# A change to a kernel

A Trainium2 kernel in Tile for eight cores. Each change is traced through the code before it is run; then its result is given, and at the end why.

## The reference

~~~python
import numpy as np
import jax
import jax.numpy as jnp
def _softmax(x, axis=-1):
    return jax.nn.softmax(x, axis=axis)
def _gelu(x):
    return jax.nn.gelu(x, approximate=True)
def _silu(x):
    return jax.nn.silu(x)
def _sigmoid(x):
    return jax.nn.sigmoid(x)
def _layernorm(x, axis=-1, eps=1e-05):
    m = jnp.mean(x, axis=axis, keepdims=True)
    v = jnp.var(x, axis=axis, keepdims=True)
    return (x - m) / jnp.sqrt(v + eps)
def _scatter_add(tgt, idx, src, axis=0):
    return tgt.at[idx].add(src)
def _segment_sum(src, seg, n):
    return jax.ops.segment_sum(src, seg, n)
kernel_name = 'mk_rec_standalone_d1_rec_r8_17ae1a'
def setup_float32(seed: int=0):
    np.random.seed(seed)
    _w = jnp.asarray
    def _rec_inputs():
        import jax
        import jax.numpy as jnp
        _rk = jax.random.key(0)
        r_x = -0.000104943 + 0.999951 * jax.random.normal(jax.random.fold_in(_rk, 1), (1024, 24, 1024), jnp.float32)
        return r_x
    r_x = _rec_inputs()
    def _L0_rec_setup():
        import jax, jax.numpy as jnp
        import numpy as np
        B = 1024
        T = 24
        S = 1024
        key = jax.random.key(0)
        k1, k2, k3, k4, k5 = jax.random.split(key, 5)
        x = jax.random.normal(k1, (B, T, S), dtype=jnp.float32)
        W1 = jax.random.normal(k2, (S, T), dtype=jnp.float32) * (1.0 / np.sqrt(T))
        b1 = jax.random.normal(k3, (S,), dtype=jnp.float32) * 0.01
        W2 = jax.random.normal(k4, (S, S), dtype=jnp.float32) * (1.0 / np.sqrt(S))
        b2 = jax.random.normal(k5, (S,), dtype=jnp.float32) * 0.01
        return {'x': x, 'W1': W1, 'b1': b1, 'W2': W2, 'b2': b2}
    _L0_rec_all = _L0_rec_setup()
    _L0_rec_in = {k: v for k, v in _L0_rec_all.items() if k in ('W1', 'b1', 'W2', 'b2')}
    del _L0_rec_all
    return {'r_x': r_x, 'L0_rec_W1': _L0_rec_in['W1'], 'L0_rec_b1': _L0_rec_in['b1'], 'L0_rec_W2': _L0_rec_in['W2'], 'L0_rec_b2': _L0_rec_in['b2']}
def reference_float32(r_x, L0_rec_W1, L0_rec_b1, L0_rec_W2, L0_rec_b2):
    import jax
    import jax.numpy as jnp
    def _L0_rec_ref(x, W1, b1, W2, b2):
        import jax, jax.numpy as jnp
        import numpy as np
        B = 1024
        T = 24
        S = 1024
        h = jax.nn.sigmoid(jnp.einsum('bts,st->bs', x, W1) + b1)
        return h @ W2.T + b2
    y = _L0_rec_ref(r_x, L0_rec_W1, L0_rec_b1, L0_rec_W2, L0_rec_b2)
    return y
_drawn_inputs = setup_float32
def setup_float32(seed=0):
    import zlib
    import numpy as np
    out = dict(_drawn_inputs(seed))
    spreads = {}
    factors = {'L0_rec_b1': 8.0, 'L0_rec_b2': 3.149}
    for name, (base, spread) in spreads.items():
        noise = np.random.default_rng([zlib.crc32(name.encode()), seed]).standard_normal(out[name].shape)
        drawn = base * np.exp(spread * noise) if base else spread * noise
        out[name] = jnp.asarray(drawn.astype(out[name].dtype))
    for name, factor in factors.items():
        out[name] = (out[name] * factor).astype(out[name].dtype)
    return out
def setup_inputs():
    return {k: jnp.asarray(v).astype(jnp.bfloat16) for k, v in setup_float32(0).items()}
def reference(**inputs):
    out = reference_float32(**{k: v.astype(jnp.float32) for k, v in inputs.items()})
    return jax.tree.map(lambda v: v.astype(jnp.bfloat16), out)
~~~

## The kernel

This version passes the check below.

~~~python
from concourse import bass, mybir
from concourse.libnrt import (
    PhysicalAddress,
    get_dma_mask_from_physical,
    logical_to_physical_core_id,
)
from concourse.masks import make_identity
DT = mybir.dt.bfloat16
F32 = mybir.dt.float32
ALU = mybir.AluOpType
ACTF = mybir.ActivationFunctionType
T, S, O = 24, 512, 1024
G, RB = 8, 32
TJ = 4
TH = T // TJ
NC_S = S // 128
NQ = 4
OQ = O // NQ
def input_shard_spec():
    return {
        "r_x": (("core_a", "core_b"), None, "hbm"),
        "L0_rec_W1": ("hbm", None),
        "L0_rec_b1": ("hbm",),
        "L0_rec_W2": (None, "hbm"),
    }
def kernel(tc, ins, outs):
    nc = tc.nc
    x, W1, b1, W2, b2 = (ins[k] for k in ("r_x", "L0_rec_W1", "L0_rec_b1", "L0_rec_W2", "L0_rec_b2"))
    out = outs[0]
    pid = nc.partition_id()
    with (
        tc.sbuf_pool(name="const", bufs=1) as cp,
        tc.sbuf_pool(name="xs", bufs=3) as xp,
        tc.sbuf_pool(name="work", bufs=2) as wp,
        tc.psum_pool(name="psw", bufs=2) as psw,
        tc.psum_pool(name="psz", bufs=2) as psz,
        tc.psum_pool(name="psy", bufs=2) as psy,
    ):
        w1s = cp.tile([128, NC_S, T], DT, name="w1s")
        b1s = cp.tile([NC_S, 128], DT, name="b1s")
        b2s = cp.tile([1, O], DT, name="b2s")
        w2s = cp.tile([128, 8, S], DT, name="w2s")
        nc.sync.dma_start(out=w1s[:], in_=W1[:, :].rearrange("(c p) t -> p c t", p=128))
        nc.scalar.dma_start(out=b1s[:], in_=b1[:].rearrange("(c p) -> c p", p=128))
        nc.scalar.dma_start(out=b2s[:], in_=b2[:].rearrange("(a o) -> a o", a=1))
        ident = cp.tile([128, 128], DT, name="ident")
        make_identity(nc, ident[:])
        mask = cp.tile([128, RB], DT, name="mask")
        nc.vector.memset(mask[:], 1.0)
        nc.gpsimd.affine_select(out=mask[:], in_=mask[:], compare_op=ALU.is_ge, fill=0.0, base=0,
                                pattern=[[-TJ, RB]], channel_multiplier=1)
        nc.gpsimd.affine_select(out=mask[:], in_=mask[:], compare_op=ALU.is_ge, fill=0.0, base=TJ - 1,
                                pattern=[[TJ, RB]], channel_multiplier=-1)
        sel = cp.tile([NC_S, NC_S, RB], DT, name="sel")
        nc.vector.memset(sel[:], 1.0)
        nc.gpsimd.affine_select(out=sel[:], in_=sel[:], compare_op=ALU.is_equal, fill=0.0, base=0,
                                pattern=[[-1, NC_S], [0, RB]], channel_multiplier=1)
        half = cp.tile([1, RB], DT, name="half")
        nc.vector.memset(half[:], 0.5)
        w1r = cp.tile([128, TH, S], DT, name="w1r")
        rep = cp.tile([T, TH, RB, TJ], DT, name="rep")
        nc.vector.memset(rep[:], 1.0)
        nc.gpsimd.affine_select(out=rep[:], in_=rep[:], compare_op=ALU.is_equal, fill=0.0, base=0,
                                pattern=[[-1, TH], [0, RB], [-TH, TJ]], channel_multiplier=1)
        pt1 = psw.tile([T, S], DT, name="pt")
        for c in range(NC_S):
            nc.tensor.transpose(pt1[:, c * 128:(c + 1) * 128], w1s[:, c, :], ident[:])
        w1t = cp.tile([T, S], DT, name="w1t")
        nc.scalar.copy(w1t[:], pt1[:])
        for th in range(TH):
            pw = psw.tile([128, S], F32, name="pw")
            nc.tensor.matmul(pw[:], lhsT=rep[:, th].rearrange("t b j -> t (b j)"), rhs=w1t[:], start=True, stop=True)
            if th % 2:
                nc.scalar.copy(w1r[:, th, :], pw[:])
            else:
                nc.vector.tensor_copy(w1r[:, th, :], pw[:])
        xs = x[:, :, :].rearrange("(g b) (j h) s -> g (b j) h s", b=RB, h=TH)
        w2t = cp.tile([128, NC_S, O], DT, name="w2t")
        ysb = cp.tile([128, G, OQ], DT, name="ysb")
        recv = cp.tile([128, 8, G, OQ], DT, name="recv")
        for g in range(G):
            xt = xp.tile([128, TH, S], DT, name="xt")
            nc.sync.dma_start(out=xt[:], in_=xs[g])
            if g == 0:
                nc.sync.dma_start(out=w2s[:], in_=W2[:, :].rearrange("(c p) s -> p c s", p=128))
                for c in range(NC_S):
                    pt = psw.tile([128, O], DT, name="pt")
                    for oc in range(8):
                        nc.tensor.transpose(pt[:, oc * 128:(oc + 1) * 128], w2s[:, oc, c * 128:(c + 1) * 128], ident[:])
                    nc.scalar.copy(w2t[:, c, :], pt[:])
            pz = psz.tile([128, NC_S, RB], F32, name="pz")
            nc.tensor.matmul(pz[:], lhsT=b1s[:], rhs=sel[:], start=True, stop=False)
            for h in range(0, TH, 3):
                nc.vector.tensor_tensor(out=xt[:, h:h + 3], in0=xt[:, h:h + 3], in1=w1r[:, h:h + 3], op=ALU.mult)
            for h in range(TH):
                for c in range(NC_S):
                    nc.tensor.matmul(pz[:, c, :], lhsT=xt[:, h, c * 128:(c + 1) * 128], rhs=mask[:],
                                     start=False, stop=(h == TH - 1 and c == NC_S - 1))
            ht = wp.tile([128, NC_S, RB], DT, name="ht")
            nc.scalar.activation(ht[:], pz[:], ACTF.Sigmoid)
            py = psy.tile([128, OQ], F32, name="py")
            for j in range(NQ):
                nc.tensor.matmul(py[32 * j:32 * j + 32, :], lhsT=half[:], rhs=b2s[:, j * OQ:(j + 1) * OQ],
                                 start=True, stop=False, tile_position=(0, 32 * j))
            for c in range(NC_S):
                for j in range(NQ):
                    nc.tensor.matmul(py[32 * j:32 * j + 32, :], lhsT=ht[:, c, :], rhs=w2t[:, c, j * OQ:(j + 1) * OQ],
                                     start=False, stop=(c == NC_S - 1), tile_position=(0, 32 * j))
            nc.vector.tensor_copy(ysb[:, g, :], py[:])
        with tc.collective(replica_groups=[list(range(8))], shared_outs=[recv[:]], sems=1) as cc:
            (arr,) = cc.sems
            for arm in tc.SwitchCoreId([mybir.EngineType.Pool]):
                rank = arm.logical % 8
                to = PhysicalAddress.from_phys(
                    logical_to_physical_core_id(arm.logical - rank, arm.node_id_4), node_id=arm.node_id_4)
                m = get_dma_mask_from_physical(arm.pa.phys, to.phys)
                cc.remote_dma(recv[:, rank], ysb[:], remote_sem=arr, pid=to.pnc, routing_id=to.rid, dma_engine_mask=m)
                if rank == 0:
                    cc.wait_inc(arr, 4 * 16 + 4 * 8, acquire=[recv[:]])
        osb = cp.tile([128, G, 4, OQ], DT, name="osb")
        with tc.If(pid == 0):
            ov = out[:, :].rearrange("(q g b) (j o) -> g j b q o", g=G, b=RB, j=NQ)
            for g in range(G):
                nc.vector.tensor_tensor(out=osb[:, g], in0=recv[:, 0::2, g], in1=recv[:, 1::2, g], op=ALU.add)
                for j in range(NQ):
                    eng = nc.sync if j % 2 == 0 else nc.scalar
                    eng.dma_start(out=ov[g, j], in_=osb[32 * j:32 * j + 32, g])
~~~

## The check

Each version is built for the chip and then run in the instruction-level simulator with its race detector on. The run must end, and the outputs must be finite and agree with the reference within bounds. A version can fail by a data race, a semaphore race, a deadlock, NaN or inf, wrong values, a read of memory that it has not written, or a refusal by the build. The simulator fills memory that was never written with NaN and refuses most reads of bytes that still belong to an earlier tile. Tile gives a tile its slot at its first write; tiles of one tag take their slots in the order in which the code first writes them, while other ready work may be reordered; a deadlock over slots is found when the kernel is built.

## Change 1, to the kernel above

~~~diff
--- before.py
+++ after.py
@@ -9,20 +9,18 @@
 F32 = mybir.dt.float32
 ALU = mybir.AluOpType
 ACTF = mybir.ActivationFunctionType
-T, S, O = 24, 512, 1024
-G, RB = 8, 32
-TJ = 4
+T, S, O = 24, 1024, 1024
+R = 128
+RB = 16
+TJ = 8
 TH = T // TJ
-NC_S = S // 128
+C = S // 128
 NQ = 4
 OQ = O // NQ
+GROUPS = [2, 2, 2, 1, 1]
+XBUFS = 4
 def input_shard_spec():
-    return {
-        "r_x": (("core_a", "core_b"), None, "hbm"),
-        "L0_rec_W1": ("hbm", None),
-        "L0_rec_b1": ("hbm",),
-        "L0_rec_W2": (None, "hbm"),
-    }
+    return {"r_x": (("core_a", "core_b", "hbm"), None, None)}
 def kernel(tc, ins, outs):
     nc = tc.nc
     x, W1, b1, W2, b2 = (ins[k] for k in ("r_x", "L0_rec_W1", "L0_rec_b1", "L0_rec_W2", "L0_rec_b2"))
@@ -30,98 +28,120 @@
     pid = nc.partition_id()
     with (
         tc.sbuf_pool(name="const", bufs=1) as cp,
-        tc.sbuf_pool(name="xs", bufs=3) as xp,
+        tc.sbuf_pool(name="xs", bufs=XBUFS) as xp,
         tc.sbuf_pool(name="work", bufs=2) as wp,
         tc.psum_pool(name="psw", bufs=2) as psw,
         tc.psum_pool(name="psz", bufs=2) as psz,
         tc.psum_pool(name="psy", bufs=2) as psy,
     ):
-        w1s = cp.tile([128, NC_S, T], DT, name="w1s")
-        b1s = cp.tile([NC_S, 128], DT, name="b1s")
+        w1s = cp.tile([128, C, T], DT, name="w1s")
+        b1s = cp.tile([C, 128], DT, name="b1s")
         b2s = cp.tile([1, O], DT, name="b2s")
-        w2s = cp.tile([128, 8, S], DT, name="w2s")
-        nc.sync.dma_start(out=w1s[:], in_=W1[:, :].rearrange("(c p) t -> p c t", p=128))
+        nc.sync.dma_start(out=w1s[:], in_=W1[:, :].rearrange("(p c) t -> p c t", c=C))
+        w2s = []
+        for k in range(4):
+            w = cp.tile([128, 2, S], DT, name=f"w2s{k}")
+            nc.sync.dma_start(out=w[:], in_=W2[256 * k:256 * k + 256, :].rearrange("(c p) s -> p c s", p=128))
+            w2s.append(w)
         nc.scalar.dma_start(out=b1s[:], in_=b1[:].rearrange("(c p) -> c p", p=128))
         nc.scalar.dma_start(out=b2s[:], in_=b2[:].rearrange("(a o) -> a o", a=1))
         ident = cp.tile([128, 128], DT, name="ident")
         make_identity(nc, ident[:])
+        rep = cp.tile([T, TH, RB, TJ], DT, name="rep")
+        nc.vector.memset(rep[:], 1.0)
+        nc.gpsimd.affine_select(out=rep[:], in_=rep[:], compare_op=ALU.is_equal, fill=0.0, base=0,
+                                pattern=[[-1, TH], [0, RB], [-TH, TJ]], channel_multiplier=1)
         mask = cp.tile([128, RB], DT, name="mask")
         nc.vector.memset(mask[:], 1.0)
         nc.gpsimd.affine_select(out=mask[:], in_=mask[:], compare_op=ALU.is_ge, fill=0.0, base=0,
                                 pattern=[[-TJ, RB]], channel_multiplier=1)
         nc.gpsimd.affine_select(out=mask[:], in_=mask[:], compare_op=ALU.is_ge, fill=0.0, base=TJ - 1,
                                 pattern=[[TJ, RB]], channel_multiplier=-1)
-        sel = cp.tile([NC_S, NC_S, RB], DT, name="sel")
+        sel = cp.tile([C, C, 32], DT, name="sel")
         nc.vector.memset(sel[:], 1.0)
         nc.gpsimd.affine_select(out=sel[:], in_=sel[:], compare_op=ALU.is_equal, fill=0.0, base=0,
-                                pattern=[[-1, NC_S], [0, RB]], channel_multiplier=1)
-        half = cp.tile([1, RB], DT, name="half")
-        nc.vector.memset(half[:], 0.5)
+                                pattern=[[-1, C], [0, 32]], channel_multiplier=1)
+        ones = cp.tile([1, 32], DT, name="ones")
+        nc.vector.memset(ones[:], 1.0)
         w1r = cp.tile([128, TH, S], DT, name="w1r")
-        rep = cp.tile([T, TH, RB, TJ], DT, name="rep")
-        nc.vector.memset(rep[:], 1.0)
-        nc.gpsimd.affine_select(out=rep[:], in_=rep[:], compare_op=ALU.is_equal, fill=0.0, base=0,
-                                pattern=[[-1, TH], [0, RB], [-TH, TJ]], channel_multiplier=1)
-        pt1 = psw.tile([T, S], DT, name="pt")
-        for c in range(NC_S):
-            nc.tensor.transpose(pt1[:, c * 128:(c + 1) * 128], w1s[:, c, :], ident[:])
-        w1t = cp.tile([T, S], DT, name="w1t")
-        nc.scalar.copy(w1t[:], pt1[:])
+        pt1 = psw.tile([T, C, 128], DT, name="pt")
+        for c in range(C):
+            nc.tensor.transpose(pt1[:, c, :], w1s[:, c, :], ident[:])
+        w1t = cp.tile([T, 128, C], DT, name="w1t")
+        nc.vector.tensor_copy(w1t[:].rearrange("t p c -> t c p"), pt1[:])
         for th in range(TH):
-            pw = psw.tile([128, S], F32, name="pw")
-            nc.tensor.matmul(pw[:], lhsT=rep[:, th].rearrange("t b j -> t (b j)"), rhs=w1t[:], start=True, stop=True)
-            if th % 2:
-                nc.scalar.copy(w1r[:, th, :], pw[:])
+            for hf in range(2):
+                pw = psw.tile([128, 512], F32, name="pw")
+                nc.tensor.matmul(pw[:], lhsT=rep[:, th].rearrange("t b j -> t (b j)"),
+                                 rhs=w1t[:].rearrange("t p c -> t (p c)")[:, 512 * hf:512 * hf + 512],
+                                 start=True, stop=True)
+                if hf:
+                    nc.scalar.copy(w1r[:, th, 512:], pw[:])
+                else:
+                    nc.vector.tensor_copy(w1r[:, th, :512], pw[:])
+        w2t = cp.tile([128, C, O], DT, name="w2t")
+        for oc in range(8):
+            pt = psw.tile([128, C, 128], DT, name="pt")
+            for c in range(C):
+                nc.tensor.transpose(pt[:, c, :], w2s[oc // 2][:, oc % 2, c * 128:(c + 1) * 128], ident[:])
+            if oc % 2:
+                nc.scalar.copy(w2t[:, :, oc * 128:oc * 128 + 128], pt[:])
             else:
-                nc.vector.tensor_copy(w1r[:, th, :], pw[:])
+                nc.vector.tensor_copy(w2t[:, :, oc * 128:oc * 128 + 128], pt[:])
         xs = x[:, :, :].rearrange("(g b) (j h) s -> g (b j) h s", b=RB, h=TH)
-        w2t = cp.tile([128, NC_S, O], DT, name="w2t")
-        ysb = cp.tile([128, G, OQ], DT, name="ysb")
-        recv = cp.tile([128, 8, G, OQ], DT, name="recv")
-        for g in range(G):
-            xt = xp.tile([128, TH, S], DT, name="xt")
-            nc.sync.dma_start(out=xt[:], in_=xs[g])
-            if g == 0:
-                nc.sync.dma_start(out=w2s[:], in_=W2[:, :].rearrange("(c p) s -> p c s", p=128))
-                for c in range(NC_S):
-                    pt = psw.tile([128, O], DT, name="pt")
-                    for oc in range(8):
-                        nc.tensor.transpose(pt[:, oc * 128:(oc + 1) * 128], w2s[:, oc, c * 128:(c + 1) * 128], ident[:])
-                    nc.scalar.copy(w2t[:, c, :], pt[:])
-            pz = psz.tile([128, NC_S, RB], F32, name="pz")
-            nc.tensor.matmul(pz[:], lhsT=b1s[:], rhs=sel[:], start=True, stop=False)
-            for h in range(0, TH, 3):
-                nc.vector.tensor_tensor(out=xt[:, h:h + 3], in0=xt[:, h:h + 3], in1=w1r[:, h:h + 3], op=ALU.mult)
-            for h in range(TH):
-                for c in range(NC_S):
-                    nc.tensor.matmul(pz[:, c, :], lhsT=xt[:, h, c * 128:(c + 1) * 128], rhs=mask[:],
-                                     start=False, stop=(h == TH - 1 and c == NC_S - 1))
-            ht = wp.tile([128, NC_S, RB], DT, name="ht")
+        ys, recvs = [], []
+        g = 0
+        for k, n in enumerate(GROUPS):
+            nr = n * RB
+            pz = psz.tile([128, C, nr], F32, name="pz")
+            nc.tensor.matmul(pz[:], lhsT=b1s[:], rhs=sel[:, :, :nr], start=True, stop=False)
+            for i in range(n):
+                xt = xp.tile([128, TH, S], DT, name="xt")
+                nc.sync.dma_start(out=xt[:], in_=xs[g])
+                g += 1
+                for h in range(TH):
+                    nc.vector.tensor_tensor(out=xt[:, h], in0=xt[:, h], in1=w1r[:, h], op=ALU.mult)
+                for h in range(TH):
+                    for c in range(C):
+                        nc.tensor.matmul(pz[:, c, i * RB:i * RB + RB], lhsT=xt[:, h, c * 128:(c + 1) * 128], rhs=mask[:],
+                                         start=False, stop=(i == n - 1 and h == TH - 1 and c == C - 1))
+            ht = wp.tile([128, C, nr], DT, name="ht")
             nc.scalar.activation(ht[:], pz[:], ACTF.Sigmoid)
             py = psy.tile([128, OQ], F32, name="py")
             for j in range(NQ):
-                nc.tensor.matmul(py[32 * j:32 * j + 32, :], lhsT=half[:], rhs=b2s[:, j * OQ:(j + 1) * OQ],
+                nc.tensor.matmul(py[32 * j:32 * j + nr, :], lhsT=ones[:, :nr], rhs=b2s[:, j * OQ:(j + 1) * OQ],
                                  start=True, stop=False, tile_position=(0, 32 * j))
-            for c in range(NC_S):
+            for c in range(C):
                 for j in range(NQ):
-                    nc.tensor.matmul(py[32 * j:32 * j + 32, :], lhsT=ht[:, c, :], rhs=w2t[:, c, j * OQ:(j + 1) * OQ],
-                                     start=False, stop=(c == NC_S - 1), tile_position=(0, 32 * j))
-            nc.vector.tensor_copy(ysb[:, g, :], py[:])
-        with tc.collective(replica_groups=[list(range(8))], shared_outs=[recv[:]], sems=1) as cc:
-            (arr,) = cc.sems
+                    nc.tensor.matmul(py[32 * j:32 * j + nr, :], lhsT=ht[:, c, :], rhs=w2t[:, c, j * OQ:(j + 1) * OQ],
+                                     start=False, stop=(c == C - 1), tile_position=(0, 32 * j))
+            y = cp.tile([128, OQ], DT, name=f"y{k}")
+            if nr < 32:
+                nc.gpsimd.memset(y[:], 0.0)
+            if nr == 32:
+                nc.scalar.copy(y[:], py[:])
+            else:
+                for j in range(NQ):
+                    eng = nc.scalar.copy if j % 2 else nc.vector.tensor_copy
+                    eng(y[32 * j:32 * j + nr], py[32 * j:32 * j + nr])
+            ys.append((y, nr))
+            recvs.append(cp.tile([128, 8, OQ], DT, name=f"recv{k}"))
+        with tc.collective(replica_groups=[list(range(8))], shared_outs=[r[:] for r in recvs], sems=len(GROUPS)) as cc:
             for arm in tc.SwitchCoreId([mybir.EngineType.Pool]):
                 rank = arm.logical % 8
                 to = PhysicalAddress.from_phys(
                     logical_to_physical_core_id(arm.logical - rank, arm.node_id_4), node_id=arm.node_id_4)
                 m = get_dma_mask_from_physical(arm.pa.phys, to.phys)
-                cc.remote_dma(recv[:, rank], ysb[:], remote_sem=arr, pid=to.pnc, routing_id=to.rid, dma_engine_mask=m)
+                for (y, nr), recv, sem in zip(ys, recvs, cc.sems):
+                    cc.remote_dma(recv[:, rank], y[:], remote_sem=sem, pid=to.pnc, routing_id=to.rid, dma_engine_mask=m)
                 if rank == 0:
-                    cc.wait_inc(arr, 4 * 16 + 4 * 8, acquire=[recv[:]])
-        osb = cp.tile([128, G, 4, OQ], DT, name="osb")
+                    for recv, sem in zip(recvs, cc.sems):
+                        cc.wait_inc(sem, 4 * 16 + 4 * 8, acquire=[recv[:]])
         with tc.If(pid == 0):
-            ov = out[:, :].rearrange("(q g b) (j o) -> g j b q o", g=G, b=RB, j=NQ)
-            for g in range(G):
-                nc.vector.tensor_tensor(out=osb[:, g], in0=recv[:, 0::2, g], in1=recv[:, 1::2, g], op=ALU.add)
+            ov = out[:, :].rearrange("(q r) (j o) -> j r q o", q=8, j=NQ)
+            r0 = 0
+            for (y, nr), recv in zip(ys, recvs):
                 for j in range(NQ):
                     eng = nc.sync if j % 2 == 0 else nc.scalar
-                    eng.dma_start(out=ov[g, j], in_=osb[32 * j:32 * j + 32, g])
+                    eng.dma_start(out=ov[j, r0:r0 + nr], in_=recv[32 * j:32 * j + nr])
+                r0 += nr
~~~

### Trace

1. Hunks in order.
 - Constants: S becomes 1024, RB 16, TJ 8, so TH = 24 // 8 = 3, C = 8, OQ = 256. GROUPS sums to 8. `r_x` is sharded three ways on its batch axis, and the weights are whole on each core.
 - Prologue: `w1s` takes a new row split, W2 comes in four tiles, and `rep`, `mask` and `sel` are resized. `w1t` is permuted and `w1r` is built in two halves. `w2t` is built before the loop from tag "pt".
 - Loop: five groups with `pz` of `[128, 8, nr]`, column-tiled `py` of `nr` rows, and tiles `y0..y4` and `recv0..recv4`.
 - Collective: five semaphores, with five remote DMAs per core.
 - Output: the addition and `osb` go, and DMAs read `recv` directly.

2. Space. The `const` bytes per partition are: w1s 384, b1s 256, b2s 2048, four w2s 16384, ident 256, rep 768, w1r 6144, w1t 2048, w2t 16384, five y 2560, five recv 20480, and about 600 for the rest. `xs` has 4 × 6144 = 24576 and `work` at most 1 KiB. The sum is under 100 KiB. In PSUM, "pt" is 8·128·2 = 2048 bytes, "pw" 2048, "pz" at most 1024 and "py" 1024, so each is one bank. Two buffers of four tags make exactly 8 banks, which fits.

3. Is W1 still in natural order? `"(p c) t -> p c t"` puts W1 row p·8 + c at w1s[p, c]. The transpose writes pt1[t, c, p]. The copy's output view `"t p c -> t c p"` stores that at w1t[t, p, c], which is flat column p·8 + c, the row number itself. The halves 0..511 and 512..1023 of `"t p c -> t (p c)"` are therefore natural s, written to `w1r[:, th, :512]` and `w1r[:, th, 512:]`. Each matmul has 512 fp32 columns, one bank. All 1024 columns for th = 0, 1, 2 have a writer.

4. Do `rep` and the x view agree? `rep` is one where t − th − 3·j = 0, so partition b·8 + j of w1r[:, th] holds W1[s, 3j + th]. The x view `"(g b) (j h) s -> g (b j) h s"` with h = 3 puts time 3j + h on the same partition. The merge of b and j is uniform, since 8·3·1024 is one batch row. The mask keeps 8b ≤ p ≤ 8b + 7, so column b sums the eight j of row b. All 24 times are covered over h.

5. `pz` accumulation. The opening matmul uses `b1s` as [8, 128] and `sel[:, :, :nr]` as [8, 8, nr]. It sets z[p, c, r] = b1[c·128 + p], matching the slice `xt[:, h, c * 128:(c + 1) * 128]`. It alone has `start=True` and covers every column, 8·32 or 8·16. By the PSUM page of the Trainium skill, this first matmul clears the bank's bits and sets those of its columns, and later matmuls without the flag add. For k = 0, i = 0 fills columns 0..15 and i = 1 fills 16..31. For k = 4, i = 0 fills 0..15. No second start hits an open group in that bank, and the next `pz` has another bank.

6. W2. Tile k holds rows 256k + 128·c + p. For oc = 5, `w2s[2][:, 1, ...]` is rows 640..767, which is 5·128 as wanted. The transposed pt[p, c, o] goes to `w2t[:, :, 640:768]`. All eight oc are written, so w2t[p, c, o] = W2[o, c·128 + p], and `ht[:, c, :]` contracts the same s. Transposes into one bank each clear bits, but none accumulates, and bf16 output from bf16 input is the permitted transpose dtype. Each innermost run is 128 elements from an even offset.

7. `py` with nr = 16. The outputs are partitions 32j..32j + 15 at column tile 32j. The starts are 0, 32, 64 and 96, legal column positions. Could the four `start=True` matmuls clear one another? The zero region is bank × the written quadrants, one quadrant per j, so they are independent. The bias `ones` is 1.0 because one core now holds the whole contraction of 1024, where the earlier half was for two partial sums. Row tiles: K = 1 and K = 128 both start at row 0, and TensorE matmuls start and complete in program order.

8. Are unwritten PSUM rows read? With nr = 32, all 128 partitions are written and one `nc.scalar.copy` reads them. With nr = 16, the copies read only `py[32 * j:32 * j + nr]`. The other rows of `y` come from `nc.gpsimd.memset(y[:], 0.0)`, an SBUF target. The memset precedes the copies in program order over overlapping bytes, so Tile orders it. The remote DMA of `y[:]` thus finds every byte written. The VectorE and ScalarE reads of one bank are for different j, hence different quadrants, and Tile serialises a bank between engines anyway.

9. Slots. xt: g = 0..3 take four slots, and g = 4 (group 2, i = 0) waits for the matmuls of g = 0, which need only w1r, mask and pz0. pz2 waits for the activation into ht0, pz3 for ht1. ht2 waits for the py0 matmuls, and py2 for the copy into y0. Every wait points to earlier work. "pt" goes pt1 and then eight tiles, each released by a copy. The W2 loads precede the x loads on SP and need no slot release. No cycle forms.

10. Semaphores. Each of the five semaphores receives one remote DMA from each of eight ranks, as the single one did. The wait value 4·16 + 4·8 = 96 with the same masks therefore holds per semaphore. `zip(ys, recvs, cc.sems)` gives group k its own semaphore on every core. Could early increments of group 1 satisfy group 0's wait? They go to another semaphore. Slots `recv[:, rank]` are disjoint across ranks, and all `recv` tiles are named in `shared_outs`.

11. Who orders the final reads? Previously VectorE read `recv`; now SP and ACT DMAs do. Each `wait_inc` has `acquire=[recv[:]]` for its own tile, so each of the five is marked as produced there, and the later DMAs depend on it through Tile. With `pid == 0` the reader is the core whose rank is 0 and which waited. The full increment of a DMA's semaphore means that its data has landed.

12. Output indices. `ov` is `"(q r) (j o) -> j r q o"` with q = 8, so r = 128. The r0 values are 0, 32, 64, 96, 112, ending at 128. Source `recv[32j:32j+nr]` is [nr, 8, 256], as is `ov[j, r0:r0 + nr]`. Local row g·16 + b equals r0 + i·16 + b. For k = 3, g = 6 and the row is 96. Every output element is written once.

13. Does rank equal the shard index? The earlier addition of `0::2` and `1::2`, stored under q, fixes (core_a, core_b) = rank // 2 and hbm as the low bit. The new tuple places hbm last, giving 2·q + hbm. That hbm index 0 is the even rank is not printed; it is the natural order, and nothing contradicts it.

14. Weighing: no fault was found. The riskiest new access is the DMA read of `recv` straight after remote writes, closed by `cc.wait_inc(sem, 4 * 16 + 4 * 8, acquire=[recv[:]])`. The residual doubt is the rank-to-shard order of step 13 and the builder's view of 16-row column tiles. The forecast is a pass.

Verdict before the run: it passes the check (chance of passing: 84 in 100).

### Result

The version passed the check.

## Why change 1 passed

A near version read memory that it had not written, or went out of bounds:

~~~text
concourse.bass_interp.WorkerFailure: Worker process crashed during simulation: 8 (exit code 1)
Worker 8 raised RuntimeError: Attempt to read data for sbuf tensor y3_637 (id: 38) accessed memory that's partially uninitialized
~~~

From that version to this one:

~~~diff
--- before.py
+++ after.py
@@ -117,4 +117,6 @@
                                      start=False, stop=(c == C - 1), tile_position=(0, 32 * j))
             y = cp.tile([128, OQ], DT, name=f"y{k}")
+            if nr < 32:
+                nc.gpsimd.memset(y[:], 0.0)
             if nr == 32:
                 nc.scalar.copy(y[:], py[:])
~~~

The weakest place is the last two groups. `GROUPS = [2, 2, 2, 1, 1]` with `RB = 16` gives `nr` = 16 for `y3` and `y4`. Their copies `eng(y[32 * j:32 * j + nr], py[32 * j:32 * j + nr])` write partitions 0–15, 32–47, 64–79 and 96–111, so 64 of 128. Yet `cc.remote_dma(recv[:, rank], y[:], ...)` reads all 128.

The line that keeps this right is `nc.gpsimd.memset(y[:], 0.0)` under `if nr < 32:`. It writes the whole SBUF tile first, and Tile orders the overlapping copies after it. The near version lacks exactly those two lines, and its message names `y3_637`, "partially uninitialized": the first tile with `nr` = 16. The message does not print the reading instruction, but that remote DMA is the only instruction in the code that reads `y`. `y0` to `y2` are filled by `nc.scalar.copy(y[:], py[:])`.

The deciding rule, that a remote DMA like this one must read only written bytes, comes from the check and the message. The padding rows never reach `out`, because the final DMAs take only `recv[32 * j:32 * j + nr]`. From the code, the near fault would thus send unused bytes on a chip; that was not run.

The received data is ordered by `cc.wait_inc(sem, 4 * 16 + 4 * 8, acquire=[recv[:]])`, which makes this core's later reads of each `recv` wait for its count.

The trace in hindsight. The forecast was right. Step 8 decided it: it asked who writes the other rows of `y` at `nr` = 16 and closed on the memset, the line whose absence failed in the near version. The space terms, eight banks, slot trips, W2 row 640 and the output offsets 0, 32, 64, 96, 112 recount correctly. Step 13 rested on an unprinted order of the `hbm` shard index; the result settles it, and also the 16-row column tiles, for the simulator. Step 14 ranked the `recv` reads as riskiest, while the near run points to the padding rows of step 8.

To carry over. When a group becomes smaller than the tile that is sent whole, list the partitions that the partial copies write and find the line that writes the rest before the full-tile DMA reads them.
